# A change to a kernel

A Trainium2 kernel in Tile for eight cores. Each change is traced through the code before it is run; then its result is given, and at the end why.

## The inputs

From the reference program:

~~~python
kernel_name = 'mk_decoder_preln_d1_seqx_r4_574ece'
~~~

The reference program's inputs, by name, type and shape, before any split over the cores:

~~~text
x: bfloat16 [32, 100, 512]
ctx_512: bfloat16 [32, 361, 128]
L0_attn_wq: bfloat16 [512, 16, 128]
L0_attn_wk: bfloat16 [512, 16, 128]
L0_attn_wv: bfloat16 [512, 16, 128]
L0_attn_wo: bfloat16 [16, 128, 512]
L0_attn_q_scale: bfloat16 [128]
L0_attn_k_scale: bfloat16 [128]
L0_xattn_Wq: bfloat16 [512, 512]
L0_xattn_Wkv_expand: bfloat16 [1024, 128]
L0_xattn_Wout: bfloat16 [512, 512]
L0_ffn_Wg: bfloat16 [1408, 512]
L0_ffn_Wu: bfloat16 [1408, 512]
L0_ffn_Wd: bfloat16 [512, 1408]
L0_ffn_Wr: bfloat16 [8, 512]
L0_ffn_Ag: bfloat16 [8, 16, 512]
L0_ffn_Bg: bfloat16 [8, 1408, 16]
L0_ffn_Au: bfloat16 [8, 16, 512]
L0_ffn_Bu: bfloat16 [8, 1408, 16]
L0_ffn_Ad: bfloat16 [8, 16, 1408]
L0_ffn_Bd: bfloat16 [8, 512, 16]
~~~

## The kernel

This version passes the check below.

~~~python
from contextlib import ExitStack
import concourse.bass as bass
import concourse.tile as tile
from concourse import mybir
from concourse.masks import make_identity
BF = mybir.dt.bfloat16
HF = mybir.dt.float16
F32 = mybir.dt.float32
U32 = mybir.dt.uint32
ACT = mybir.ActivationFunctionType
ALU = mybir.AluOpType
AX = mybir.AxisListType
NB = 4
T = 100
TT = NB * T
D = 512
KT = 4
H = 16
DFF = 1408
NI = 11
HT2 = 200
def input_shard_spec():
    return {
        "x": (("core_a", "core_b", "hbm"), None, None),
        "ctx_512": (("core_a", "core_b", "hbm"), None, None),
    }
class Sched:
    GAP = 0.13
    def __init__(self, slots):
        self.t = 0.0
        self.cur = 0.0
        self.eng = {"A": 0.0, "D": 0.0, "P": 0.0}
        self.slots = {k: [0.0] * n for k, n in slots.items()}
        self.held = {}
        self.ev = {}
        self.chains = []
    def add(self, bursts, ready=0.0, dense=False):
        self.chains.append([list(bursts), ready, dense])
    def post(self, e, d):
        st = max(self.eng[e], self.cur + self.GAP)
        self.eng[e] = self.cur = st + d
    def pick(self, da, dd):
        a = max(self.eng["A"], self.cur + self.GAP) + da
        d = max(self.eng["D"], self.cur + self.GAP) + dd
        e = "A" if a < d else "D"
        self.post(e, da if e == "A" else dd)
        return e
    def done(self, name):
        self.ev[name] = self.cur + self.GAP
    def free(self, key):
        tag, i = self.held.pop(key)
        self.slots[tag][i] = self.cur + self.GAP
    def hold(self, tag, key):
        self.held[key] = (tag, self.took[tag])
        del self.took[tag]
    def run(self):
        while self.chains:
            best = None
            for c in self.chains:
                fn, dur, tags, evs = c[0][0]
                at = c[1]
                for e in evs:
                    at = max(at, self.ev.get(e, 1e9))
                for tag in tags:
                    at = max(at, min(self.slots[tag]))
                if at <= self.t:
                    best = (c, self.t)
                    break
                if best is None or at < best[1]:
                    best = (c, at)
            c, at = best
            assert at < 1e8, ("stuck", [x[0][0][3] for x in self.chains])
            fn, dur, tags, evs = c[0].pop(0)
            self.t = at + dur
            self.cur = self.t
            self.took = {}
            for tag in tags:
                i = self.slots[tag].index(min(self.slots[tag]))
                self.slots[tag][i] = 1e9
                self.took[tag] = i
            self.rel = {}
            fn()
            for tag, i in self.took.items():
                self.slots[tag][i] = self.rel.get(tag, self.cur) + self.GAP
            c[1] = self.t if c[2] or self.cur == self.t else self.cur + self.GAP
            if not c[0]:
                self.chains.remove(c)
def win(b):
    return 128 if b < NB - 1 else T
def kernel(tc, ins, outs):
    nc = tc.nc
    ins = {k: v[tuple([slice(None)] * len(v.shape))] for k, v in ins.items()}
    out = outs[0][:, :, :]
    with ExitStack() as es:
        const = es.enter_context(tc.sbuf_pool(name="const", bufs=1))
        wts = es.enter_context(tc.sbuf_pool(name="wts", bufs=1))
        act = es.enter_context(tc.sbuf_pool(name="act", bufs=1))
        wk = es.enter_context(tc.sbuf_pool(name="wk", bufs=2))
        psum = es.enter_context(tc.psum_pool(name="psum", bufs=1))
        p1c = tc.sbuf_pool(name="p1", bufs=1)
        p1 = p1c.__enter__()
        NBUF = {"mm": 2, "rb": 2, "S": 2, "po": 2}
        def ps(tag, shape, dtype=F32):
            return psum.tile(shape, dtype, tag=tag, name="ps_" + tag, bufs=NBUF[tag])
        x_sb = act.tile([128, NB, D], BF, name="x_sb")
        for b in range(NB):
            nc.sync.dma_start(out=x_sb[:T, b, :], in_=ins["x"][b])
        wq, wk_, wv = [], [], []
        def load_qkv(hg, which):
            for lst, n in which:
                t = p1.tile([128, KT, 512], BF, name="w", tag="w" + n, bufs=4)
                src = ins["L0_attn_w" + n].rearrange("(k p) h d -> p k (h d)", p=128)
                nc.sync.dma_start(out=t[:], in_=src[:, :, hg * 512:(hg + 1) * 512])
                lst.append(t)
        load_qkv(0, ((wq, "q"), (wk_, "k"), (wv, "v")))
        qks = const.tile([128, 2], BF, name="qks")
        nc.scalar.dma_start(out=qks[:, 0:1], in_=ins["L0_attn_q_scale"].unsqueeze(1))
        nc.scalar.dma_start(out=qks[:, 1:2], in_=ins["L0_attn_k_scale"].unsqueeze(1))
        for hg in range(1, 4):
            load_qkv(hg, ((wq, "q"), (wk_, "k"), (wv, "v")))
        wo = wts.tile([128, H, D], BF, name="wo")
        for g in range(4):
            nc.sync.dma_start(out=wo[:, g * 4:g * 4 + 4, :],
                              in_=ins["L0_attn_wo"][g * 4:g * 4 + 4].rearrange("h d e -> d h e"))
        ctxT = act.tile([128, NB, 112], BF, name="ctxT")
        for b in range(NB):
            nc.sync.dma_start_transpose(out=ctxT[:, b:b + 1, :], in_=ins["ctx_512"][b, 0:112, :])
        wkvT = wts.tile([128, 1, 1024], BF, name="wkvT")
        nc.sync.dma_start_transpose(out=wkvT[:], in_=ins["L0_xattn_Wkv_expand"])
        wqT = wts.tile([128, KT, 512], BF, name="wqT")
        nc.sync.dma_start_transpose(out=wqT[:], in_=ins["L0_xattn_Wq"])
        woT = wts.tile([128, KT, 512], BF, name="woT")
        nc.sync.dma_start_transpose(out=woT[:], in_=ins["L0_xattn_Wout"])
        wrn = wk.tile([8, 512], BF, name="wrn", tag="wrn", bufs=1)
        nc.sync.dma_start(out=wrn[:], in_=ins["L0_ffn_Wr"])
        wgT = wts.tile([128, KT, DFF], BF, name="wgT")
        nc.sync.dma_start_transpose(out=wgT[:], in_=ins["L0_ffn_Wg"])
        wuT = wts.tile([128, KT, DFF], BF, name="wuT")
        nc.sync.dma_start_transpose(out=wuT[:], in_=ins["L0_ffn_Wu"])
        sqk = const.tile([128, 1], F32, name="sqk")
        nc.vector.tensor_tensor(out=sqk[:], in0=qks[:, 0:1], in1=qks[:, 1:2], op=ALU.mult)
        identb = const.tile([128, 128], BF, name="identb")
        make_identity(nc, identb[:])
        identh = const.tile([128, 128], HF, name="identh")
        nc.vector.tensor_copy(out=identh[:], in_=identb[:])
        ones128 = const.tile([128, 128], BF, name="ones128")
        nc.vector.memset(ones128[:], 1.0)
        maskz = const.tile([128, 4, T], F32, name="maskz")
        nc.gpsimd.memset(maskz[:], 0.0)
        maskb = const.tile([128, 4, T], HF, name="maskb")
        nc.gpsimd.affine_select(out=maskb[:], in_=maskz[:], pattern=[[0, 4], [-1, T]], compare_op=ALU.is_ge,
                                fill=-30000.0, base=0, channel_multiplier=1)
        eps6 = const.tile([128, 1], F32, name="eps6")
        nc.vector.memset(eps6[:], 1e-6)
        iota8 = const.tile([128, 8], F32, name="iota8")
        nc.gpsimd.iota(iota8[:], pattern=[[1, 8]], base=0, channel_multiplier=0, allow_small_or_imprecise_dtypes=True)
        mhalf = const.tile([128, 1], F32, name="mhalf")
        nc.vector.memset(mhalf[:], -0.5)
        nc.scalar.preload_act_table_set("natural_log_exp_and_others")
        es.enter_context(tc.manual_schedule(engines={mybir.EngineType.PE}))
        sc = Sched(NBUF)
        MM2, MM4, MM5, MM1 = 0.1025, 0.205, 0.263, 0.054
        def evac(out_, in_, da, dd):
            if sc.pick(da, dd) == "A":
                nc.scalar.copy(out=out_, in_=in_)
            else:
                nc.vector.tensor_copy(out=out_, in_=in_)
        def ln_apply(src_b):
            st = wk.tile([128, 6], F32, name="st", tag="st", bufs=4)
            nc.vector.bn_stats(out=st[:T], in_=src_b)
            mv = wk.tile([128, 2], F32, name="mv", tag="mv", bufs=4)
            nc.vector.bn_aggr(out=mv[:T], in_=st[:T])
            vv = wk.tile([128, 1], F32, name="vv", tag="vv", bufs=4)
            nc.vector.tensor_scalar(out=vv[:T], in0=mv[:T, 1:2], scalar1=1e-5, scalar2=None, op0=ALU.add)
            rs = wk.tile([128, 1], F32, name="rs", tag="rs", bufs=4)
            nc.gpsimd.tensor_tensor(out=rs[:T], in0=vv[:T], in1=mhalf[:T], op=ALU.pow)
            xn = wk.tile([128, D], HF, name="xn", tag="xn", bufs=3)
            nc.vector.tensor_scalar(out=xn[:T], in0=src_b, scalar1=mv[:T, 0:1], scalar2=rs[:T], op0=ALU.subtract,
                                    op1=ALU.mult)
            for e, d in (("D", 0.6), ("D", 0.3), ("P", 0.5), ("D", 0.55)):
                sc.post(e, d)
            return xn
        def ln_T(xn, dstT, b):
            pt = ps("po", [128, KT, T], HF)
            for k in range(KT):
                nc.tensor.transpose(pt[:, k, :], xn[:T, k * 128:(k + 1) * 128], identh[:T, :T])
            evac(dstT[:, :, b * T:(b + 1) * T], pt[:], 0.384, 0.273)
        xnT = p1.tile([128, KT, TT], HF, name="xnT")
        for b in range(NB):
            def f(b=b, xn=ln_apply(x_sb[:T, b, :])):
                ln_T(xn, xnT, b)
                sc.done(("xn", b))
            sc.add([(f, 0.33, ["po"], [])], 6.0 + 0.8 * b)
        oT = act.tile([128, H, TT], HF, name="oT")
        RW, HT, VS, RQ, SQ = {}, {}, {}, {}, {}
        def c_qk(s):
            h, hg = divmod(s, 4)
            c = slice(h * HT2, h * HT2 + HT2)
            bursts = []
            prev = [("S", s - 2, bb) for bb in range(2)] if s >= 2 else []
            for nm, w in (("q", wq[hg]), ("k", wk_[hg])):
                for jj in range(2):
                    def f(nm=nm, w=w, jj=jj):
                        if jj == 0:
                            RW[nm, s] = p1.tile([128, 4, HT2], HF, name="rw" + nm, tag="rw" + nm, bufs=2)
                            SQ[nm, s] = p1.tile([128, 4, HT2], BF, name="sq" + nm, tag="sq" + nm, bufs=2)
                        rw = RW[nm, s]
                        j2 = slice(2 * jj, 2 * jj + 2)
                        p = ps("mm", [128, 2, HT2])
                        for u in range(2):
                            j = 2 * jj + u
                            for k in range(KT):
                                nc.tensor.matmul(p[:, u, :], lhsT=w[:, k, j * 128:(j + 1) * 128], rhs=xnT[:, k, c],
                                                 start=(k == 0), stop=(k == KT - 1))
                        evac(rw[:, j2, :], p[:], 0.384, 0.48)
                        sc.rel["mm"] = sc.cur
                        nc.vector.tensor_tensor(out=SQ[nm, s][:, j2, :], in0=rw[:, j2, :], in1=rw[:, j2, :], op=ALU.mult)
                        sc.post("D", 0.28)
                        sc.done(("sq" + nm, s, jj))
                    bursts.append((f, 8 * MM2, ["mm"], prev + [("xn", 2 * h), ("xn", 2 * h + 1)] + [("w", hg, nm)]))
            return bursts
        def c_normq(s):
            def f():
                sst = ps("rb", [128, 2, 4])
                for bb in range(2):
                    for j in range(4):
                        w = 128 if bb == 0 else T
                        nc.tensor.matmul(sst[:w, bb, j:j + 1], lhsT=SQ["q", s][:, j, bb * T:bb * T + w],
                                         rhs=ones128[:, 0:1], start=True, stop=True)
                lq = wk.tile([128, 8], F32, name="lq", tag="lq")
                nc.scalar.activation(out=lq[:T], in_=sst[:T].rearrange("p b j -> p (b j)"), func=ACT.Ln, bias=eps6[:T],
                                     scale=1.0 / 128)
                rq = wk.tile([128, 2, 4], F32, name="rq", tag="rq", bufs=3)
                nc.scalar.activation(out=rq[:T].rearrange("p b j -> p (b j)"), in_=lq[:T], func=ACT.Exp, scale=-0.5)
                sc.post("A", 0.1)
                sc.post("A", 0.2)
                RQ[s] = rq
                sc.done(("rq", s))
            return [(f, 0.5, ["rb"], [("sqq", s, 0), ("sqq", s, 1)])]
        def c_normk(s):
            bursts = []
            for jj in range(2):
                def f(jj=jj):
                    if jj == 0:
                        HT[s] = p1.tile([128, 4, HT2], HF, name="htk", tag="htk", bufs=2)
                    j2 = slice(2 * jj, 2 * jj + 2)
                    ss = ps("rb", [128, 2, HT2])
                    nc.tensor.matmul(ss[:].rearrange("p a t -> p (a t)"), lhsT=ones128[:],
                                     rhs=SQ["k", s][:, j2, :].rearrange("p a t -> p (a t)"), start=True, stop=True)
                    ln = p1.tile([128, 2, HT2], F32, name="ln", tag="ln", bufs=1)
                    nc.scalar.activation(out=ln[:], in_=ss[:], func=ACT.Ln, bias=eps6[:], scale=1.0 / 128)
                    sc.post("A", 0.384)
                    sc.rel["rb"] = sc.cur
                    rr = p1.tile([128, 2, HT2], HF, name="rr", tag="rr", bufs=1)
                    nc.scalar.activation(out=rr[:], in_=ln[:], func=ACT.Exp, scale=-0.5)
                    sc.post("A", 0.4)
                    nc.vector.scalar_tensor_tensor(out=HT[s][:, j2, :], in0=RW["k", s][:, j2, :], scalar=sqk[:], in1=rr[:],
                                                   op0=ALU.mult, op1=ALU.mult)
                    sc.post("D", 0.45)
                    sc.done(("ht", s, jj))
                bursts.append([(f, MM4, ["rb"], [("sqk", s, jj)] + ([("S", s - 2, 0), ("S", s - 2, 1)] if s >= 2 else []))])
            return bursts
        def c_v(s):
            h, hg = divmod(s, 4)
            bursts = []
            for bb in range(2):
                def f(bb=bb):
                    if bb == 0:
                        VS[s] = p1.tile([128, 2, 512], HF, name="v", tag="v", bufs=2)
                    b = 2 * h + bb
                    p = ps("mm", [128, 512])
                    for k in range(KT):
                        nc.tensor.matmul(p[:win(b)], lhsT=xnT[:, k, b * T:b * T + win(b)], rhs=wv[hg][:, k, :],
                                         start=(k == 0), stop=(k == KT - 1))
                    evac(VS[s][:T, bb, :], p[:T], 0.478, 0.6)
                    sc.done(("v", s, bb))
                bursts.append((f, 4 * MM5, ["mm"], [("w", hg, "v"), ("xn", min(2 * h + bb + 1, 3))]
                               + ([("o", s - 2, 0), ("o", s - 2, 1)] if s >= 2 else [])))
            return bursts
        def c_attn(s, bb):
            h, hg = divmod(s, 4)
            b = 2 * h + bb
            w = 128 if bb == 0 else T
            o = bb * T
            X = {}
            def f1():
                q, k, rq = RW["q", s], HT[s], RQ[s]
                S = ps("S", [128, 4, T])
                for j in range(4):
                    nc.tensor.matmul(S[:w, j, :], lhsT=q[:, j, o:o + w], rhs=k[:, j, o:o + T], start=True, stop=True)
                sc.done(("S", s, bb))
                nm_ = wk.tile([128, 4], F32, name="nmx", tag="nmx", bufs=4)
                nc.vector.tensor_reduce(out=nm_[:T], in_=S[:T], axis=AX.X, op=ALU.max, negate=True)
                nb_ = wk.tile([128, 4], F32, name="nbx", tag="nbx", bufs=4)
                nc.vector.tensor_tensor(out=nb_[:T], in0=nm_[:T], in1=rq[:T, bb, :], op=ALU.mult)
                den = wk.tile([128, 4], F32, name="den", tag="den", bufs=4)
                P = wk.tile([128, 4, T], HF, name="P", tag="P", bufs=4)
                for j in range(4):
                    nc.scalar.activation(out=P[:T, j, :], in_=S[:T, j, :], func=ACT.Exp, bias=nb_[:T, j:j + 1],
                                         scale=rq[:T, bb, j:j + 1], accum_out=den[:T, j:j + 1])
                sc.post("D", 0.48)
                sc.post("D", 0.07)
                sc.post("A", 1.3)
                sc.rel["S"] = sc.cur
                rden = wk.tile([128, 4], F32, name="rden", tag="rden", bufs=4)
                nc.vector.reciprocal(out=rden[:T], in_=den[:T])
                sc.post("D", 0.1)
                X["Pn"] = Pn = wk.tile([128, 4, T], HF, name="Pn", tag="Pn", bufs=4)
                nc.gpsimd.tensor_tensor(out=Pn[:T], in0=P[:T], in1=rden[:T].unsqueeze(2).to_broadcast([T, 4, T]),
                                        op=ALU.mult)
                sc.post("P", 1.0)
            def f2():
                pt = ps("po", [128, 4, T], HF)
                for j in range(4):
                    nc.tensor.transpose(pt[:T, j, :], X["Pn"][:T, j, :], identh[:T, :T])
                X["PT"] = wk.tile([128, 4, T], HF, name="PT", tag="PT", bufs=4)
                evac(X["PT"][:T], pt[:T], 0.384, 0.3)
            def f3():
                O = ps("po", [128, 4, T])
                for j in range(4):
                    nc.tensor.matmul(O[:, j, :], lhsT=VS[s][:T, bb, j * 128:(j + 1) * 128], rhs=X["PT"][:T, j, :],
                                     start=True, stop=True)
                evac(oT[:, hg * 4:hg * 4 + 4, b * T:(b + 1) * T], O[:], 0.384, 0.48)
                sc.done(("o", s, bb))
            return [(f1, 4 * MM1, ["S"], [("ht", s, 0), ("ht", s, 1), ("rq", s)]), (f2, 4 * MM1, ["po"], []),
                    (f3, 4 * MM1, ["po"], [("v", s, bb)])]
        k2z = act.tile([128, 4, NB, 4, T], HF, name="k2z")
        nc.gpsimd.memset(k2z[:], 0.0)
        sc.eng["P"] = 13.0
        wrT = wts.tile([128, KT, 8], BF, name="wrT")
        v2 = act.tile([128, NB, H, 33], HF, name="v2")
        nc.vector.memset(v2[:, :, :, 32:33], 1.0)
        def c_kv2():
            bursts = []
            def fr():
                pt = ps("po", [128, KT, 8], BF)
                for k in range(KT):
                    nc.tensor.transpose(pt[:, k, :], wrn[:, k * 128:(k + 1) * 128], identb[:8, :8])
                evac(wrT[:], pt[:], 0.1, 0.1)
            bursts.append((fr, 0.1, ["po"], []))
            for m in range(4):
                def f(m=m):
                    p = ps("mm", [128, NB, T])
                    nc.tensor.matmul(p[:], lhsT=wkvT[:, 0, m * 128:(m + 1) * 128], rhs=ctxT[:, :, 0:T], start=True,
                                     stop=True)
                    for j in range(4):
                        evac(k2z[32 * j:32 * j + 32, m, :, j, :], p[32 * j:32 * j + 32], 0.384, 0.48)
                    sc.done(("k2", m))
                bursts.append((f, MM4, ["mm"], []))
            for b in range(NB):
                def f(b=b):
                    p = ps("mm", [128, 512])
                    nc.tensor.matmul(p[:112], lhsT=ctxT[:, b, :], rhs=wkvT[:, 0, 512:1024], start=True, stop=True)
                    evac(v2[:T, b, :, 0:32], p[:T].rearrange("p (h d) -> p h d", h=H), 0.478, 0.6)
                    sc.done(("v2", b))
                bursts.append((f, MM5, ["mm"], []))
            return bursts
        x1 = act.tile([128, NB, D], F32, name="x1")
        xn2T = act.tile([128, KT, TT], HF, name="xn2T")
        xn3T = act.tile([128, KT, TT], HF, name="xn3T")
        q2 = act.tile([128, 4, TT], HF, name="q2")
        masks = act.tile([128, 4, NB, 8], BF, name="masks")
        maskT = act.tile([128, 4, TT], BF, name="maskT")
        last_exp = [None]
        AT2 = {}
        def c_wo(b):
            X = {}
            bursts = []
            bb = b % 2
            for g in range(4):
                def f(g=g):
                    if g == 0:
                        X["p"] = ps("mm", [128, D])
                        sc.hold("mm", ("wo", b))
                    p = X["p"]
                    for h in range(4 * g, 4 * g + 4):
                        nc.tensor.matmul(p[:T], lhsT=oT[:, h, b * T:(b + 1) * T], rhs=wo[:, h, :], start=(h == 0),
                                         stop=(h == H - 1))
                    if g == 3:
                        nc.vector.tensor_tensor(out=x1[:T, b, :], in0=p[:T], in1=x_sb[:T, b, :], op=ALU.add)
                        sc.post("D", 0.6)
                        sc.free(("wo", b))
                        X["xn"] = ln_apply(x1[:T, b, :])
                ev = [("o", 4 * (b // 2) + 3, bb)] if g == 3 else [("o", 4 * (b // 2) + (3 if b < 2 else 2), bb)]
                bursts.append((f, 4 * MM5, ["mm"] if g == 0 else [], ev + ([("v", 7, 1)] if b >= 2 else [])))
            def ft():
                ln_T(X["xn"], xn2T, b)
            def fq():
                p = ps("mm", [128, 4, T])
                for m in range(4):
                    for k in range(KT):
                        nc.tensor.matmul(p[:, m, :], lhsT=wqT[:, k, m * 128:(m + 1) * 128],
                                         rhs=xn2T[:, k, b * T:(b + 1) * T], start=(k == 0), stop=(k == KT - 1))
                nc.scalar.mul(out=q2[:, :, b * T:(b + 1) * T], in_=p[:], mul=float(32.0 ** -0.5))
                sc.post("A", 0.384)
                sc.done(("q2", b))
            return bursts + [(ft, 4 * MM1, ["po"], []), (fq, 16 * MM1, ["mm"], [])]
        def c_xattn(b, m):
            X = {}
            def f1():
                S = ps("S", [128, 4, T])
                Sf = S[:T].rearrange("p a t -> p (a t)")
                nc.tensor.matmul(Sf, lhsT=q2[:, m, b * T:(b + 1) * T],
                                 rhs=k2z[:, m, b, :, :].rearrange("p a t -> p (a t)"), start=True, stop=False)
                nc.tensor.matmul(Sf, lhsT=identh[:, 0:T], rhs=maskb[:].rearrange("p a t -> p (a t)"), start=False,
                                 stop=True)
                nm_ = wk.tile([128, 4], F32, name="nmx", tag="nmx", bufs=4)
                nc.vector.tensor_reduce(out=nm_[:T], in_=S[:T], axis=AX.X, op=ALU.max, negate=True)
                X["P"] = P = wk.tile([128, 4, T], HF, name="P", tag="P", bufs=4)
                for j in range(4):
                    nc.scalar.activation(out=P[:T, j, :], in_=S[:T, j, :], func=ACT.Exp, bias=nm_[:T, j:j + 1])
                sc.post("D", 0.48)
                sc.post("A", 0.92)
            def f2():
                pt = ps("po", [128, 4, T], HF)
                for j in range(4):
                    nc.tensor.transpose(pt[:T, j, :], X["P"][:T, j, :], identh[:T, :T])
                X["PT"] = wk.tile([128, 4, T], HF, name="PT", tag="PT", bufs=4)
                evac(X["PT"][:T], pt[:T], 0.384, 0.3)
            def f3():
                if b not in AT2:
                    AT2[b] = wk.tile([128, H, 32], HF, name="at2", tag="at2")
                O2 = ps("rb", [128, 4, 33])
                for j in range(4):
                    nc.tensor.matmul(O2[:T, j, :], lhsT=X["PT"][:T, j, :], rhs=v2[:T, b, m * 4 + j, :], start=True, stop=True)
                rden = wk.tile([128, 4, 1], F32, name="rden2", tag="rden2", bufs=4)
                nc.vector.reciprocal(out=rden[:T], in_=O2[:T, :, 32:33])
                nc.vector.tensor_tensor(out=AT2[b][:T, 4 * m:4 * m + 4, :], in0=O2[:T, :, 0:32],
                                        in1=rden[:T].to_broadcast([T, 4, 32]), op=ALU.mult)
                sc.post("D", 0.13)
                sc.post("D", 0.22)
                sc.done(("at2", b, m))
            return [(f1, 2 * MM4, ["S"], [("q2", b), ("k2", m)]), (f2, 4 * MM1, ["po"], []),
                    (f3, 0.2, ["rb"], [("v2", b)])]
        def c_xout(b):
            X = {}
            def f1():
                pt = ps("po", [128, KT, T], HF)
                at2f = AT2[b][:].rearrange("p h d -> p (h d)")
                for k in range(KT):
                    nc.tensor.transpose(pt[:, k, :], at2f[:T, k * 128:(k + 1) * 128], identh[:T, :T])
                X["at2T"] = wk.tile([128, KT, T], HF, name="at2T", tag="at2T")
                evac(X["at2T"][:], pt[:], 0.384, 0.273)
            def f2():
                p = ps("mm", [128, D])
                for k in range(KT):
                    nc.tensor.matmul(p[:T], lhsT=X["at2T"][:, k, :], rhs=woT[:, k, :], start=(k == 0), stop=(k == KT - 1))
                nc.vector.tensor_tensor(out=x1[:T, b, :], in0=p[:T], in1=x1[:T, b, :], op=ALU.add)
                sc.post("D", 0.6)
                sc.rel["mm"] = sc.cur
                X["xn"] = ln_apply(x1[:T, b, :])
            def f3():
                ln_T(X["xn"], xn3T, b)
                sc.done(("xn3", b))
            def f4():
                p = ps("mm", [128, 8])
                for k in range(KT):
                    nc.tensor.matmul(p[:T], lhsT=xn3T[:, k, b * T:b * T + T], rhs=wrT[:, k, :], start=(k == 0),
                                     stop=(k == KT - 1))
                X["me"] = router_tail(b, p)
            def f5():
                mp = ps("mm", [128, 4, T])
                for kd in range(4):
                    nc.tensor.matmul(mp[:, kd, :], lhsT=X["me"][:T, kd * 8:(kd + 1) * 8, :].rearrange("p e r -> p (e r)"),
                                     rhs=identb[:T, :T], start=True, stop=True)
                evac(maskT[:, :, b * T:(b + 1) * T], mp[:], 0.384, 0.48)
                sc.done(("mask", b))
            return [(f1, 4 * MM1, ["po"], [("at2", b, m) for m in range(4)]), (f2, 4 * MM5, ["mm"], []),
                    (f3, 4 * MM1, ["po"], []), (f4, 0.2, ["mm"], []), (f5, 4 * MM1, ["mm"], [])]
        def router_tail(b, p):
            mx = wk.tile([128, 1], F32, name="rmx", tag="rmx")
            nc.vector.tensor_reduce(out=mx[:T], in_=p[:T], axis=AX.X, op=ALU.max, negate=True)
            pr = wk.tile([128, 8], F32, name="pr", tag="pr")
            sm = wk.tile([128, 1], F32, name="sm", tag="sm")
            last_exp[0] = nc.scalar.activation(out=pr[:T], in_=p[:T], func=ACT.Exp, bias=mx[:T], accum_out=sm[:T])
            rsm = wk.tile([128, 1], F32, name="rsm", tag="rsm")
            nc.vector.reciprocal(out=rsm[:T], in_=sm[:T])
            nc.vector.tensor_scalar(out=pr[:T], in0=pr[:T], scalar1=rsm[:T], scalar2=None, op0=ALU.mult)
            m8 = wk.tile([128, 8], F32, name="m8", tag="m8")
            nc.vector.max(out=m8[:T], in_=pr[:T])
            ix = wk.tile([128, 8], U32, name="ix", tag="ix")
            nc.vector.max_index(out=ix[:T], in_max=m8[:T], in_values=pr[:T])
            ixf = wk.tile([128, 2], F32, name="ixf", tag="ixf")
            nc.vector.tensor_copy(out=ixf[:T], in_=ix[:T, 0:2])
            m1 = wk.tile([128, 8], F32, name="m1", tag="m1")
            nc.vector.tensor_scalar(out=masks[:T, 0, b, :], in0=iota8[:T], scalar1=ixf[:T, 0:1], scalar2=2.0,
                                    op0=ALU.is_equal, op1=ALU.mult)
            nc.vector.tensor_scalar(out=m1[:T], in0=iota8[:T], scalar1=ixf[:T, 1:2], scalar2=2.0, op0=ALU.is_equal,
                                    op1=ALU.mult)
            nc.vector.tensor_tensor(out=masks[:T, 1, b, :], in0=m1[:T], in1=masks[:T, 0, b, :], op=ALU.subtract)
            nc.vector.tensor_scalar(out=masks[:T, 2, b, :], in0=masks[:T, 0, b, :], scalar1=m8[:T, 0:1], scalar2=None,
                                    op0=ALU.mult)
            nc.vector.tensor_scalar(out=masks[:T, 3, b, :], in0=m1[:T], scalar1=m8[:T, 1:2], scalar2=None, op0=ALU.mult)
            me = wk.tile([128, 32, 16], BF, name="me", tag="me")
            nc.vector.tensor_copy(out=me[:T].rearrange("p (k e) r -> p k e r", k=4),
                                  in_=masks[:T, :, b, :].unsqueeze(3).to_broadcast([T, 4, 8, 16]))
            for e, d in (("D", 0.13), ("A", 0.25), ("D", 1.0)):
                sc.post(e, d)
            sc.rel["mm"] = sc.cur
            sc.done(("rexp", b))
            sc.post("D", 1.0)
            return me
        for i, (hg, nm) in enumerate((hg, nm) for hg in range(4) for nm in "qkv"):
            sc.ev["w", hg, nm] = 7.0 + 1.6 * i
        for s in range(8):
            sc.add(c_normq(s))
            for cb in c_normk(s):
                sc.add(cb)
            for bb in range(2):
                sc.add(c_attn(s, bb))
        for b in range(NB):
            sc.add(c_wo(b))
            for m in range(4):
                sc.add(c_xattn(b, m))
            sc.add(c_xout(b))
        dense = []
        for s in range(8):
            dense += c_qk(s) + c_v(s)
        sc.add(dense, dense=True)
        sc.add(c_kv2(), 40.0, dense=True)
        sc.run()
        p1c.__exit__(None, None, None)
        late = es.enter_context(tc.sbuf_pool(name="late", bufs=1, reuse_waits="tile"))
        aT = {}
        for n in "gu":
            aT[n] = late.tile([128, KT, 128], BF, name="aT" + n)
            nc.sync.dma_start_transpose(out=aT[n][:], in_=ins["L0_ffn_A" + n].rearrange("e r d -> (e r) d"))
        bT = {}
        for n in "gu":
            natb = late.tile([128, NI, 8, 16], BF, name="natb", tag="natb", bufs=2)
            for e in range(8):
                nc.sync.dma_start(out=natb[:, :, e, :], in_=ins["L0_ffn_B" + n][e].rearrange("(i p) r -> p i r", p=128))
            bT[n] = late.tile([128, NI, 128], BF, name="bT" + n)
            nc.sync.dma_start_transpose(out=bT[n][:], in_=natb[:].rearrange("p i e r -> p (i e r)"))
        adT = late.tile([128, NI, 128], BF, name="adT")
        nc.sync.dma_start_transpose(out=adT[:], in_=ins["L0_ffn_Ad"].rearrange("e r f -> (e r) f"))
        wdT = late.tile([128, NI, D], BF, name="wdT")
        nc.sync.dma_start_transpose(out=wdT[:], in_=ins["L0_ffn_Wd"])
        natbd = late.tile([128, 4, 8, 16], BF, name="natbd", tag="natbd", bufs=1)
        for i in range(4):
            nc.sync.dma_start(out=natbd[:, i], in_=ins["L0_ffn_Bd"][:, i * 128:(i + 1) * 128, :].rearrange("e p r -> p e r"))
        bdT = late.tile([128, 4, 128], BF, name="bdT")
        nc.sync.dma_start_transpose(out=bdT[:], in_=natbd[:].rearrange("p i e r -> p (i e r)"))
        tm = late.tile([128, 2, 2, TT], BF, name="tm")
        hb = late.tile([128, NI, TT], BF, name="hb")
        mine = late.tile([128, NB, D], BF, name="mine")
        first_silu = [None]
        def ffn_half(h):
            c = slice(h * HT2, h * HT2 + HT2)
            X = {"GU": {}, "HV": {}}
            def ft():
                tp = ps("mm", [128, 2, HT2])
                for s in range(2):
                    for k in range(KT):
                        nc.tensor.matmul(tp[:, s, :], lhsT=aT["gu"[s]][:, k, :], rhs=xn3T[:, k, c], start=(k == 0),
                                         stop=(k == KT - 1))
                for v in range(2):
                    nc.vector.tensor_tensor(out=tm[:, :, v, c], in0=tp[:],
                                            in1=maskT[:, v, c].unsqueeze(1).to_broadcast([128, 2, HT2]), op=ALU.mult)
                    sc.post("D", 0.48)
                sc.done(("tm", h))
                X["dacc"] = ps("po", [128, 2, HT2])
            ready = [("xn3", b) for b in (2 * h, 2 * h + 1)] + [("rexp", b) for b in range(NB)]
            sc.add([(ft, 8 * MM2, ["mm"], ready + [("mask", 2 * h), ("mask", 2 * h + 1)])])
            def glu(i, dst):
                GU = X["GU"][i]
                sg = wk.tile([128, HT2], BF, name="sg", tag="sg", bufs=4)
                si = nc.scalar.activation(out=sg[:], in_=GU[:, 0, :], func=ACT.Silu)
                if first_silu[0] is None:
                    first_silu[0] = si
                    tc.add_manual_dep(si.ins, last_exp[0].ins.name,
                                      mybir.DependencyInfo(mybir.DependencyClass.NoSync, mybir.DependencyReason.DATA),
                                      reason="activation table order")
                nc.vector.tensor_tensor(out=dst, in0=sg[:], in1=GU[:, 1, :], op=ALU.mult)
                sc.post("A", 0.22)
                sc.post("D", 0.28)
            def lora(i, v):
                for s, bt in ((0, bT["g"]), (1, bT["u"])):
                    nc.tensor.matmul(X["GU"][i][:, s, :], lhsT=bt[:, i, :], rhs=tm[:, s, v - 1, c], start=False,
                                     stop=True, skip_group_check=True)
                X["HV"][i, v] = wk.tile([128, HT2], BF, name="hv", tag="hv", bufs=8)
                glu(i, X["HV"][i, v][:])
            def down(i, v):
                nc.tensor.matmul(X["dacc"][:, v - 1, :], lhsT=adT[:, i, :], rhs=X["HV"][i, v][:],
                                 start=(i == 0 and v == 1), stop=(i == NI - 1), skip_group_check=True)
            def c_tile(i):
                tag = "S" if i % 2 else "rb"
                def f1():
                    X["GU"][i] = GU = ps(tag, [128, 2, HT2])
                    sc.hold(tag, ("GU", h, i))
                    for s, wT in ((0, wgT), (1, wuT)):
                        for k in range(KT):
                            nc.tensor.matmul(GU[:, s, :], lhsT=wT[:, k, i * 128:(i + 1) * 128], rhs=xn3T[:, k, c],
                                             start=(k == 0 and s == 0), stop=(k == KT - 1), skip_group_check=True)
                    glu(i, hb[:, i, c])
                    sc.done(("hb", h, i))
                def f2():
                    lora(i, 1)
                def f3():
                    lora(i, 2)
                    sc.free(("GU", h, i))
                def f4():
                    down(i, 1)
                    down(i, 2)
                    sc.done(("down", h, i))
                return [(f1, 8 * MM2, [tag], ready), (f2, 2 * MM2, [], [("tm", h)]), (f3, 2 * MM2, [], []),
                        (f4, 2 * MM2, [], [("down", h, i - 1)] if i else [])]
            for i in range(NI):
                sc.add(c_tile(i))
            def fd():
                X["dm"] = wk.tile([128, 2, HT2], BF, name="dm", tag="dm")
                nc.vector.tensor_tensor(out=X["dm"][:], in0=X["dacc"][:], in1=maskT[:, 2:4, c], op=ALU.mult)
                sc.post("D", 0.48)
                sc.done(("dm", h))
            sc.add([(fd, 0.0, [], [("down", h, NI - 1)])])
            def c_out(b):
                Y = {}
                bursts = []
                for g, (i0, i1) in enumerate(((0, 4), (4, 8), (8, NI))):
                    def f(i0=i0, i1=i1):
                        if i0 == 0:
                            Y["p"] = ps("mm", [128, D])
                            sc.hold("mm", ("wd", b))
                        for i in range(i0, i1):
                            nc.tensor.matmul(Y["p"][:T], lhsT=hb[:, i, b * T:(b + 1) * T], rhs=wdT[:, i, :],
                                             start=(i == 0), stop=False)
                    bursts.append((f, (i1 - i0) * MM5, ["mm"] if g == 0 else [], [("hb", h, i1 - 1), ("tm", 1 if h else 0)]))
                def f():
                    o = (b % 2) * T
                    for v in range(2):
                        nc.tensor.matmul(Y["p"][:T], lhsT=X["dm"][:, v, o:o + T], rhs=bdT[:].rearrange("p a b -> p (a b)"),
                                         start=False, stop=(v == 1))
                    nc.vector.tensor_tensor(out=mine[:T, b, :], in0=Y["p"][:T], in1=x1[:T, b, :], op=ALU.add)
                    sc.post("D", 0.6)
                    sc.free(("wd", b))
                return bursts + [(f, 2 * MM5, [], [("dm", h)])]
            for b in (2 * h, 2 * h + 1):
                sc.add(c_out(b))
        print("MODEL attention end", sc.t, sc.eng)
        ffn_half(0)
        ffn_half(1)
        sc.run()
        print("MODEL end", sc.t, sc.eng)
        for b in range(NB):
            every = late.tile([128, 8, D], BF, name="every", tag="every", bufs=2)
            with tc.collective(replica_groups=[list(range(8))], shared_outs=[every[:T]], sems=1) as cc:
                (recv,) = cc.sems
                inc = cc.remote_dma_broadcast_einops(every[:T], mine[:T, b, :], remote_sem=recv, repeat="R p f -> S p R f")
                cc.wait_inc(recv, inc, acquire=[every[:T]])
            nc.sync.dma_start(out=out.rearrange("(r b) t d -> t r b d", r=8)[:, :, b, :], in_=every[:T])
~~~

## The check

Each version is built for the chip and then run in the instruction-level simulator with its race detector on. The run must end, and the outputs must be finite and agree with the reference within bounds. A version can fail by a data race, a semaphore race, a deadlock, NaN or inf, wrong values, a read of memory that it has not written, or a refusal by the build. The simulator fills memory that was never written with NaN and refuses most reads of bytes that still belong to an earlier tile. Tile gives a tile its slot at its first write; tiles of one tag take their slots in the order in which the code first writes them, while other ready work may be reordered; a deadlock over slots is found when the kernel is built.

## Change 1, to the kernel above

~~~diff
--- before.py
+++ after.py
@@ -29,20 +29,31 @@
     def __init__(self, slots):
         self.t = 0.0
         self.cur = 0.0
-        self.eng = {"A": 0.0, "D": 0.0, "P": 0.0}
+        self.eng = {"A": [], "D": [], "P": []}
+        self.busy = {"A": 0.0, "D": 0.0, "P": 0.0}
         self.slots = {k: [0.0] * n for k, n in slots.items()}
         self.held = {}
         self.ev = {}
         self.chains = []
+        self.idle = []
+        self.last = 0.0
     def add(self, bursts, ready=0.0, dense=False):
         self.chains.append([list(bursts), ready, dense])
+    def place(self, e, d):
+        at = self.cur + self.GAP
+        n = 0
+        for n, (a, b) in enumerate(self.eng[e]):
+            if at + d <= a:
+                return at, n
+            at = max(at, b)
+        return at, len(self.eng[e])
     def post(self, e, d):
-        st = max(self.eng[e], self.cur + self.GAP)
-        self.eng[e] = self.cur = st + d
+        at, n = self.place(e, d)
+        self.eng[e].insert(n, (at, at + d))
+        self.busy[e] += d
+        self.cur = at + d
     def pick(self, da, dd):
-        a = max(self.eng["A"], self.cur + self.GAP) + da
-        d = max(self.eng["D"], self.cur + self.GAP) + dd
-        e = "A" if a < d else "D"
+        e = "A" if self.place("A", da)[0] + da < self.place("D", dd)[0] + dd else "D"
         self.post(e, da if e == "A" else dd)
         return e
     def done(self, name):
@@ -72,6 +83,8 @@
             assert at < 1e8, ("stuck", [x[0][0][3] for x in self.chains])
             fn, dur, tags, evs = c[0].pop(0)
             self.t = at + dur
+            for e in self.eng:
+                self.eng[e] = [x for x in self.eng[e] if x[1] > self.t]
             self.cur = self.t
             self.took = {}
             for tag in tags:
@@ -79,6 +92,9 @@
                 self.slots[tag][i] = 1e9
                 self.took[tag] = i
             self.rel = {}
+            if at > self.last + 0.2:
+                self.idle.append((round(self.last, 2), round(at - self.last, 2), tags, evs, getattr(fn, "__qualname__", "")[40:]))
+            self.last = self.t
             fn()
             for tag, i in self.took.items():
                 self.slots[tag][i] = self.rel.get(tag, self.cur) + self.GAP
@@ -145,6 +161,13 @@
         nc.vector.tensor_copy(out=identh[:], in_=identb[:])
         ones128 = const.tile([128, 128], BF, name="ones128")
         nc.vector.memset(ones128[:], 1.0)
+        csel = const.tile([128, 4, 128], BF, name="csel")
+        nc.vector.memset(csel[:], 0.0)
+        rsel = const.tile([128, 4, 128], HF, name="rsel")
+        nc.vector.memset(rsel[:], 0.0)
+        for j in range(4):
+            nc.vector.memset(csel[:, j, 32 * j:32 * j + 32], 1.0)
+            nc.vector.memset(rsel[32 * j:32 * j + 1, j, :], 1.0)
         maskz = const.tile([128, 4, T], F32, name="maskz")
         nc.gpsimd.memset(maskz[:], 0.0)
         maskb = const.tile([128, 4, T], HF, name="maskb")
@@ -158,7 +181,7 @@
         nc.vector.memset(mhalf[:], -0.5)
         nc.scalar.preload_act_table_set("natural_log_exp_and_others")
         es.enter_context(tc.manual_schedule(engines={mybir.EngineType.PE}))
-        sc = Sched(NBUF)
+        sc = Sched({**NBUF, "P": 4, "Pn": 4, "PT": 4, "xn": 3, "at2": 2, "me": 2, "at2T": 2})
         MM2, MM4, MM5, MM1 = 0.1025, 0.205, 0.263, 0.054
         def evac(out_, in_, da, dd):
             if sc.pick(da, dd) == "A":
@@ -238,27 +261,35 @@
                 sc.done(("rq", s))
             return [(f, 0.5, ["rb"], [("sqq", s, 0), ("sqq", s, 1)])]
         def c_normk(s):
-            bursts = []
+            X = {}
+            prev = [("S", s - 2, 0), ("S", s - 2, 1)] if s >= 2 else []
+            def f0():
+                ss = ps("rb", [128, HT2])
+                for j in range(4):
+                    nc.tensor.matmul(ss[:], lhsT=csel[:, j, :], rhs=SQ["k", s][:, j, :], start=(j == 0), stop=(j == 3))
+                ln = p1.tile([128, HT2], F32, name="ln", tag="ln", bufs=1)
+                nc.scalar.activation(out=ln[:], in_=ss[:], func=ACT.Ln, bias=eps6[:], scale=1.0 / 128)
+                sc.post("A", 0.29)
+                sc.rel["rb"] = sc.cur
+                X["rr"] = p1.tile([128, HT2], HF, name="rr", tag="rr", bufs=2)
+                nc.scalar.activation(out=X["rr"][:], in_=ln[:], func=ACT.Exp, scale=-0.5)
+                sc.post("A", 0.27)
+            bursts = [(f0, 4 * MM2, ["rb"], [("sqk", s, 0), ("sqk", s, 1)])]
             for jj in range(2):
                 def f(jj=jj):
                     if jj == 0:
                         HT[s] = p1.tile([128, 4, HT2], HF, name="htk", tag="htk", bufs=2)
                     j2 = slice(2 * jj, 2 * jj + 2)
-                    ss = ps("rb", [128, 2, HT2])
-                    nc.tensor.matmul(ss[:].rearrange("p a t -> p (a t)"), lhsT=ones128[:],
-                                     rhs=SQ["k", s][:, j2, :].rearrange("p a t -> p (a t)"), start=True, stop=True)
-                    ln = p1.tile([128, 2, HT2], F32, name="ln", tag="ln", bufs=1)
-                    nc.scalar.activation(out=ln[:], in_=ss[:], func=ACT.Ln, bias=eps6[:], scale=1.0 / 128)
-                    sc.post("A", 0.384)
-                    sc.rel["rb"] = sc.cur
-                    rr = p1.tile([128, 2, HT2], HF, name="rr", tag="rr", bufs=1)
-                    nc.scalar.activation(out=rr[:], in_=ln[:], func=ACT.Exp, scale=-0.5)
-                    sc.post("A", 0.4)
-                    nc.vector.scalar_tensor_tensor(out=HT[s][:, j2, :], in0=RW["k", s][:, j2, :], scalar=sqk[:], in1=rr[:],
+                    R = ps("rb", [128, 2, HT2])
+                    for u in range(2):
+                        nc.tensor.matmul(R[:, u, :], lhsT=rsel[:, 2 * jj + u, :], rhs=X["rr"][:], start=True, stop=True)
+                    nc.vector.scalar_tensor_tensor(out=HT[s][:, j2, :], in0=RW["k", s][:, j2, :], scalar=sqk[:], in1=R[:],
                                                    op0=ALU.mult, op1=ALU.mult)
-                    sc.post("D", 0.45)
+                    sc.post("D", 0.5)
                     sc.done(("ht", s, jj))
-                bursts.append([(f, MM4, ["rb"], [("sqk", s, jj)] + ([("S", s - 2, 0), ("S", s - 2, 1)] if s >= 2 else []))])
+                    if jj == 0:
+                        sc.cur = sc.t
+                bursts.append((f, 2 * MM2, ["rb"], prev))
             return bursts
         def c_v(s):
             h, hg = divmod(s, 4)
@@ -295,6 +326,7 @@
                 nc.vector.tensor_tensor(out=nb_[:T], in0=nm_[:T], in1=rq[:T, bb, :], op=ALU.mult)
                 den = wk.tile([128, 4], F32, name="den", tag="den", bufs=4)
                 P = wk.tile([128, 4, T], HF, name="P", tag="P", bufs=4)
+                sc.hold("Pn", ("Pn", s, bb))
                 for j in range(4):
                     nc.scalar.activation(out=P[:T, j, :], in_=S[:T, j, :], func=ACT.Exp, bias=nb_[:T, j:j + 1],
                                          scale=rq[:T, bb, j:j + 1], accum_out=den[:T, j:j + 1])
@@ -310,23 +342,26 @@
                                         op=ALU.mult)
                 sc.post("P", 1.0)
             def f2():
+                sc.free(("Pn", s, bb))
+                sc.hold("PT", ("PT", s, bb))
                 pt = ps("po", [128, 4, T], HF)
                 for j in range(4):
                     nc.tensor.transpose(pt[:T, j, :], X["Pn"][:T, j, :], identh[:T, :T])
                 X["PT"] = wk.tile([128, 4, T], HF, name="PT", tag="PT", bufs=4)
                 evac(X["PT"][:T], pt[:T], 0.384, 0.3)
             def f3():
+                sc.free(("PT", s, bb))
                 O = ps("po", [128, 4, T])
                 for j in range(4):
                     nc.tensor.matmul(O[:, j, :], lhsT=VS[s][:T, bb, j * 128:(j + 1) * 128], rhs=X["PT"][:T, j, :],
                                      start=True, stop=True)
                 evac(oT[:, hg * 4:hg * 4 + 4, b * T:(b + 1) * T], O[:], 0.384, 0.48)
                 sc.done(("o", s, bb))
-            return [(f1, 4 * MM1, ["S"], [("ht", s, 0), ("ht", s, 1), ("rq", s)]), (f2, 4 * MM1, ["po"], []),
+            return [(f1, 4 * MM1, ["S", "P", "Pn"], [("ht", s, 0), ("ht", s, 1), ("rq", s)]), (f2, 4 * MM1, ["po", "PT"], []),
                     (f3, 4 * MM1, ["po"], [("v", s, bb)])]
         k2z = act.tile([128, 4, NB, 4, T], HF, name="k2z")
         nc.gpsimd.memset(k2z[:], 0.0)
-        sc.eng["P"] = 13.0
+        sc.eng["P"] = [(7.0, 13.0)]
         wrT = wts.tile([128, KT, 8], BF, name="wrT")
         v2 = act.tile([128, NB, H, 33], HF, name="v2")
         nc.vector.memset(v2[:, :, :, 32:33], 1.0)
@@ -381,9 +416,11 @@
                         sc.post("D", 0.6)
                         sc.free(("wo", b))
                         X["xn"] = ln_apply(x1[:T, b, :])
+                        sc.hold("xn", ("xn2", b))
                 ev = [("o", 4 * (b // 2) + 3, bb)] if g == 3 else [("o", 4 * (b // 2) + (3 if b < 2 else 2), bb)]
-                bursts.append((f, 4 * MM5, ["mm"] if g == 0 else [], ev + ([("v", 7, 1)] if b >= 2 else [])))
+                bursts.append((f, 4 * MM5, ["mm"] if g == 0 else ["xn"] if g == 3 else [], ev + ([("v", 7, 1)] if b >= 2 else [])))
             def ft():
+                sc.free(("xn2", b))
                 ln_T(X["xn"], xn2T, b)
             def fq():
                 p = ps("mm", [128, 4, T])
@@ -406,18 +443,24 @@
                                  stop=True)
                 nm_ = wk.tile([128, 4], F32, name="nmx", tag="nmx", bufs=4)
                 nc.vector.tensor_reduce(out=nm_[:T], in_=S[:T], axis=AX.X, op=ALU.max, negate=True)
+                sc.hold("P", ("P", b, m))
                 X["P"] = P = wk.tile([128, 4, T], HF, name="P", tag="P", bufs=4)
                 for j in range(4):
                     nc.scalar.activation(out=P[:T, j, :], in_=S[:T, j, :], func=ACT.Exp, bias=nm_[:T, j:j + 1])
                 sc.post("D", 0.48)
                 sc.post("A", 0.92)
             def f2():
+                sc.free(("P", b, m))
+                sc.hold("PT", ("PT2", b, m))
                 pt = ps("po", [128, 4, T], HF)
                 for j in range(4):
                     nc.tensor.transpose(pt[:T, j, :], X["P"][:T, j, :], identh[:T, :T])
                 X["PT"] = wk.tile([128, 4, T], HF, name="PT", tag="PT", bufs=4)
                 evac(X["PT"][:T], pt[:T], 0.384, 0.3)
             def f3():
+                sc.free(("PT2", b, m))
+                if m == 0:
+                    sc.hold("at2", ("at2", b))
                 if b not in AT2:
                     AT2[b] = wk.tile([128, H, 32], HF, name="at2", tag="at2")
                 O2 = ps("rb", [128, 4, 33])
@@ -430,11 +473,13 @@
                 sc.post("D", 0.13)
                 sc.post("D", 0.22)
                 sc.done(("at2", b, m))
-            return [(f1, 2 * MM4, ["S"], [("q2", b), ("k2", m)]), (f2, 4 * MM1, ["po"], []),
-                    (f3, 0.2, ["rb"], [("v2", b)])]
+            return [(f1, 2 * MM4, ["S", "P"], [("q2", b), ("k2", m)]), (f2, 4 * MM1, ["po", "PT"], []),
+                    (f3, 0.2, ["rb"] + (["at2"] if m == 0 else []), [("v2", b)] + ([("at2", b, 0)] if m else []))]
         def c_xout(b):
             X = {}
             def f1():
+                sc.free(("at2", b))
+                sc.hold("at2T", ("at2T", b))
                 pt = ps("po", [128, KT, T], HF)
                 at2f = AT2[b][:].rearrange("p h d -> p (h d)")
                 for k in range(KT):
@@ -442,6 +487,7 @@
                 X["at2T"] = wk.tile([128, KT, T], HF, name="at2T", tag="at2T")
                 evac(X["at2T"][:], pt[:], 0.384, 0.273)
             def f2():
+                sc.free(("at2T", b))
                 p = ps("mm", [128, D])
                 for k in range(KT):
                     nc.tensor.matmul(p[:T], lhsT=X["at2T"][:, k, :], rhs=woT[:, k, :], start=(k == 0), stop=(k == KT - 1))
@@ -449,7 +495,9 @@
                 sc.post("D", 0.6)
                 sc.rel["mm"] = sc.cur
                 X["xn"] = ln_apply(x1[:T, b, :])
+                sc.hold("xn", ("xn3", b))
             def f3():
+                sc.free(("xn3", b))
                 ln_T(X["xn"], xn3T, b)
                 sc.done(("xn3", b))
             def f4():
@@ -458,15 +506,17 @@
                     nc.tensor.matmul(p[:T], lhsT=xn3T[:, k, b * T:b * T + T], rhs=wrT[:, k, :], start=(k == 0),
                                      stop=(k == KT - 1))
                 X["me"] = router_tail(b, p)
+                sc.hold("me", ("me", b))
             def f5():
+                sc.free(("me", b))
                 mp = ps("mm", [128, 4, T])
                 for kd in range(4):
                     nc.tensor.matmul(mp[:, kd, :], lhsT=X["me"][:T, kd * 8:(kd + 1) * 8, :].rearrange("p e r -> p (e r)"),
                                      rhs=identb[:T, :T], start=True, stop=True)
                 evac(maskT[:, :, b * T:(b + 1) * T], mp[:], 0.384, 0.48)
                 sc.done(("mask", b))
-            return [(f1, 4 * MM1, ["po"], [("at2", b, m) for m in range(4)]), (f2, 4 * MM5, ["mm"], []),
-                    (f3, 4 * MM1, ["po"], []), (f4, 0.2, ["mm"], []), (f5, 4 * MM1, ["mm"], [])]
+            return [(f1, 4 * MM1, ["po", "at2T"], [("at2", b, m) for m in range(4)]), (f2, 4 * MM5, ["mm", "xn"], []),
+                    (f3, 4 * MM1, ["po"], []), (f4, 0.2, ["mm", "me"], []), (f5, 4 * MM1, ["mm"], [])]
         def router_tail(b, p):
             mx = wk.tile([128, 1], F32, name="rmx", tag="rmx")
             nc.vector.tensor_reduce(out=mx[:T], in_=p[:T], axis=AX.X, op=ALU.max, negate=True)
@@ -504,8 +554,7 @@
             sc.ev["w", hg, nm] = 7.0 + 1.6 * i
         for s in range(8):
             sc.add(c_normq(s))
-            for cb in c_normk(s):
-                sc.add(cb)
+            sc.add(c_normk(s))
             for bb in range(2):
                 sc.add(c_attn(s, bb))
         for b in range(NB):
@@ -636,11 +685,11 @@
                 return bursts + [(f, 2 * MM5, [], [("dm", h)])]
             for b in (2 * h, 2 * h + 1):
                 sc.add(c_out(b))
-        print("MODEL attention end", sc.t, sc.eng)
+        print("MODEL attention end", sc.t, sc.busy)
         ffn_half(0)
         ffn_half(1)
         sc.run()
-        print("MODEL end", sc.t, sc.eng)
+        print("MODEL end", sc.t, sc.busy)
         for b in range(NB):
             every = late.tile([128, 8, D], BF, name="every", tag="every", bufs=2)
             with tc.collective(replica_groups=[list(range(8))], shared_outs=[every[:T]], sems=1) as cc:
~~~

### Trace

1. Diff in order.
 - `Sched`: `eng` becomes interval lists; `busy`, `idle`, `last` and `place` are new.
 - Const pool: new `csel` (BF) and `rsel` (HF), each [128,4,128].
 - Model slots are added for P, Pn, PT, xn, at2, me and at2T.
 - `c_normk`: one `ss` [128,200] in `rb`, `ln` [128,200] bufs=1, `rr` [128,200] bufs=2, then two `R` [128,2,200] tiles in `rb`. It is now one chain of three bursts.
 - `hold`/`free` pairs are added in attention, wo, xattn, xout and router.
 - The prints use `sc.busy`.

2. Selector arithmetic. `csel[:, j, 32 * j:32 * j + 32]` is 1 on all partitions. As lhsT it gives `ss[m,t] = sum_p SQ[p,j,t]` for m in 32j..32j+31 and adds 0 elsewhere.
 - j=0 has start=True and fills rows 0-31, writing zeros to 32-127. j=1 and j=2 add rows 32-63 and 64-95. j=3 adds 96-127 and stops.
 - All 128 rows end as positive head sums, so Ln and Exp(-0.5) are finite on every row.
 - `rsel[32 * j:32 * j + 1, j, :]` is the single row 32j, so `R[m,u,t] = rr[32*(2jj+u), t]`. For jj=1, u=1 that is row 96, head 3.
 - The value equals the old all-ones broadcast. The HF rounding of `rr` existed before, and multiplying by 1.0 keeps it.

3. Could `R` lose data when u=1 starts? It lies in one bank (1600 B). The Trainium skill's PSUM page says a first matmul clears written bits over the bank, not data. Group u=0 is a single finished matmul, so its values survive. The four `ss` matmuls are consecutive on PE with no other start in that bank between them.

4. Operand legality. The `scalar_tensor_tensor` reads `RW` from SBUF, `sqk` as a pointer and `R` from PSUM: one PSUM tensor input, all from partition 0. Its output is HF in SBUF. BF×BF and HF×HF matmuls have matching dtypes. The `rsel` memsets start at partitions 0, 32, 64 and 96, after whole-tile zeroing on the same tile, a WAW that Tile orders.

5. Does `rr` (bufs=2) deadlock the fixed PE order? `f0(s)` needs `sqk(s)`, made by `c_qk(s)`, which needs both `("S", s-2, bb)`. Those need `ht(s-2)`, posted after the R matmuls read `rr(s-2)`. For s=2, `rr(0)`'s readers are already emitted; for s=7, `rr(5)`'s are. Only s-1 and s can be live. `ln` is read within `f0`, so one slot serves.
 - `HT` is allocated in burst jj=0, which carries `prev`; `HT(s-2)`'s readers are emitted by then.
 - SQ and RW keep their gates: `S(s)` needs both `rq(s)` and `ht(s)`.

6. `sc.cur = sc.t` after jj=0 marks the `rb` slot free in the model before the DVE finishes. Is that a race? The model only orders emission. The real tile's next writer waits for its release, which depends on a multiply already emitted. PE may stall, nothing more.

7. `place`: intervals stay sorted because the insert happens at the found index; pruning removes only those ending by `self.t`, and `cur >= self.t`. Overwriting `sc.eng["P"]` with `[(7.0, 13.0)]` discards earlier model entries only. `pick` then names A or D; both can read PSUM, and the scales are unchanged.

8. Hold/free balance. `run` fills `took` before `fn()`, and `hold` removes the entry, so the end loop skips it.
 - f1 of attention: P goes back, Pn is held; f2 frees Pn and holds PT; f3 frees PT.
 - xattn: P then PT. m=0 holds at2; m=1..3 wait on `("at2", b, 0)`, so `AT2[b]` is always created under the held slot. xout f1 frees it.
 - wo g=3 lists `["xn"]`, holds it, and `ft` frees it. `me` and `at2T` pair likewise. Every key is unique, xn2 and xn3 separate included.

9. Can the model get stuck on PT or at2? Attention (s,bb) may hold PT while waiting for `v(s)`; the dense order puts `v(s-1)` before `qk(s)`, so at most two PT wait that way, and of the attention events the `v(s)` bursts list only `o(s-2)`.
 - xattn: b=2's m=0 waits for an at2 slot held by b=0 or b=1, and could sit on PT with its m=1..3. A stick needs four such holders before b=0 and b=1 finish f2.
 - wo(2) needs `v(7,1)` and `o(6,0)`, late; chains of b=0 and b=1 stand earlier in the list and win ties.
 - `c_kv2` is last in priority, but emits all k2 before any v2, so b=0's tiles normally get P and PT first. The exact model times cannot be formed here; this stays a possible assertion, unlikely.

10. FFN tags: `hv` has 8 slots, two per tile, freed by f4. Five tiles past f2 with the first's f4 unissued would cycle. f4 follows f3 by about 0.9 model units (A 0.22, D 0.28, gaps), under one tile's PE time of 1.43, so about two tiles are outstanding. Backfilling generally shortens that lag.

11. SBUF bytes per partition, padded to 32.
 - const 5376 (with csel and rsel 2048); wts 49216; act 56064.
 - p1 74080: weights 49152, xnT 3200, rw and sq 12800, htk 3200, v 4096, ln 800, rr 832.
 - wk 27808.
 - Sum 212544, against about 208 KiB (about 212,800), so about 300 B remain. The Trainium skill's SBUF page gives the usable size only as about 208 KiB.
 - `late` is about 62 KB and replaces p1, so it is smaller. The net growth is about 1.3 KB: the new constants less the halved `ln`. The total fits on the printed tiles, though small hidden constants would eat into the margin.

12. Other readers of `ones128` (normq) remain. The `idle` append slices a string and is harmless; `sc.add(c_normk(s))` now receives a flat list, matching `add`.

13. Weighing: the numerics are equivalent, slot gates cover the new tiles, and emission follows stricter holds than before. The riskiest new access is `R` reading `rr` rows at 32j, closed by the `csel` column blocks that fill all 128 rows. Residual risks are the roughly 300 B of space and a stuck model. The forecast is a pass.

Verdict before the run: it passes the check (chance of passing: 77 in 100).

### Result

The version passed the check.

## Why change 1 passed

A near version deadlocked:

~~~text
concourse.bass_interp.DeadlockException: Deadlock detected!
Tile PT_1797 (needed by I-1798, InstTensorCopy from kernel.py::188) is waiting for a slot of tag 'PT' (without tag= or offset=, a tile's tag is its name) of pool 'wk' (bufs=4); all of that tag's slots are held by PT_1643, PT_1674, PT_1758, PT_1790.
Tile ps_po_1844 (needed by I-1845, InstMatmult from kernel.py::209) is waiting for a slot of tag 'po' of pool 'psum' (bufs=2); all of that tag's slots are held by ps_po_1792, ps_po_1824.
If the tiles on a line above must be live at the same time, raise bufs= for their tag or give some of them another tag.
[cut]
~~~

From that version to this one (the hunks that bear on the fault; 8 others are left out):

~~~diff
--- before.py
+++ after.py
@@ -182,5 +182,5 @@
         nc.scalar.preload_act_table_set("natural_log_exp_and_others")
         es.enter_context(tc.manual_schedule(engines={mybir.EngineType.PE}))
-        sc = Sched(NBUF)
+        sc = Sched({**NBUF, "P": 4, "Pn": 4, "PT": 4, "xn": 3, "at2": 2, "me": 2, "at2T": 2})
         MM2, MM4, MM5, MM1 = 0.1025, 0.205, 0.263, 0.054
         def evac(out_, in_, da, dd):
@@ -342,4 +343,6 @@
                 sc.post("P", 1.0)
             def f2():
+                sc.free(("Pn", s, bb))
+                sc.hold("PT", ("PT", s, bb))
                 pt = ps("po", [128, 4, T], HF)
                 for j in range(4):
@@ -348,4 +351,5 @@
                 evac(X["PT"][:T], pt[:T], 0.384, 0.3)
             def f3():
+                sc.free(("PT", s, bb))
                 O = ps("po", [128, 4, T])
                 for j in range(4):
@@ -354,5 +358,5 @@
                 evac(oT[:, hg * 4:hg * 4 + 4, b * T:(b + 1) * T], O[:], 0.384, 0.48)
                 sc.done(("o", s, bb))
-            return [(f1, 4 * MM1, ["S"], [("ht", s, 0), ("ht", s, 1), ("rq", s)]), (f2, 4 * MM1, ["po"], []),
+            return [(f1, 4 * MM1, ["S", "P", "Pn"], [("ht", s, 0), ("ht", s, 1), ("rq", s)]), (f2, 4 * MM1, ["po", "PT"], []),
                     (f3, 4 * MM1, ["po"], [("v", s, bb)])]
         k2z = act.tile([128, 4, NB, 4, T], HF, name="k2z")
@@ -444,4 +451,6 @@
                 sc.post("A", 0.92)
             def f2():
+                sc.free(("P", b, m))
+                sc.hold("PT", ("PT2", b, m))
                 pt = ps("po", [128, 4, T], HF)
                 for j in range(4):
@@ -450,4 +459,7 @@
                 evac(X["PT"][:T], pt[:T], 0.384, 0.3)
             def f3():
+                sc.free(("PT2", b, m))
+                if m == 0:
+                    sc.hold("at2", ("at2", b))
                 if b not in AT2:
                     AT2[b] = wk.tile([128, H, 32], HF, name="at2", tag="at2")
~~~

The place most likely to break was slot order under a fixed PE order. The kernel puts PE under `tc.manual_schedule`, so PE instructions run in the order `Sched.run` emits them, while `wk` tags such as `PT` have four real slots.

In the near version the model was `Sched(NBUF)`, which knew only the PSUM tags. It could therefore emit a fifth f2, which writes a new `PT`, before the f3 that reads an older one. The message shows this: `PT_1797` waits while `PT_1643`, `PT_1674`, `PT_1758` and `PT_1790` hold all four slots. `ps_po_1844`, needed by an `InstMatmult`, also waits, with both `po` slots held. Likely, the copy into `PT_1797` is what would empty one of those `po` tiles, and the f3 that would free a `PT` stands later in PE order; the printed part is cut.

The lines that prevent it are `"PT": 4` in the model, `sc.hold("PT", ("PT", s, bb))` with `["po", "PT"]` on f2, and `sc.free(("PT", s, bb))` at the head of f3, with the same pair for `PT2`. A fifth f2 is now not picked until an f3 has been emitted. The rule comes from the code and the message: the emission order must respect the slot count.

On a chip. No chip run of this version is shown, and a pass in the simulator leaves that open.

The trace in hindsight. The forecast was right. Steps 8 and 9 decided it: 8 pairs each hold with its free, and 9 asks whether the held `PT` or `at2` can jam the model.

Step 9's "at most two PT wait that way" holds for the wait on `v(s)`: `c_v(s-1)` precedes `c_qk(s)`, so only the two `bb` chains of one s can wait there. It does not bound all holders, since f3 also needs a `po` slot and chains whose `v` is done may hold `PT` too. The limit on all of them is the four modelled slots.

Step 8's account of `took` and `hold` matches `run`. Step 9's possible assertion and step 11's fit, which rested on unseen builder constants, are settled by the pass. Step 10's threshold is wrong: a tile takes one `hv` in f2 and one in f3, so five tiles past f2 may hold as few as six, and the wait begins only at a ninth `hv` with no f4 emitted. Its lag rested on estimated model times; the build found no deadlock there.

To carry over. When a hand-made model fixes the PE order, check for every multi-buffered tag written in one burst and read in a later burst that it is counted in that model, held from write to reading burst, with the real number of slots, or that event gates or the emission order put the old tile's readers before the new write.
